# A change to a kernel

A Trainium2 kernel in raw Bass. Each change is traced through the code before it is run; then its result is given, and at the end why.

## The inputs

From the reference program:

~~~python
kernel_name = 'mk_flamingo_gated_d1_seqx_r4_3ae2ac'
~~~

The reference program's inputs, by name, type and shape:

~~~text
x: float32 [8, 512, 256]
ctx_1024: float32 [8, 512, 256]
g_xattn: float32 [1]
g_ffn: float32 [1]
L0_xattn_Wq: float32 [256, 256]
L0_xattn_bq: float32 [256]
L0_xattn_Wk: float32 [256, 256]
L0_xattn_bk: float32 [256]
L0_xattn_Wv: float32 [256, 256]
L0_xattn_bv: float32 [256]
L0_xattn_Wo: float32 [256, 256]
L0_xattn_bo: float32 [256]
L0_ffn_clip_x: float32 [1]
L0_ffn_clip_down: float32 [1]
L0_ffn_w_gate: float32 [704, 256]
L0_ffn_w_up: float32 [704, 256]
L0_ffn_w_down: float32 [256, 704]
~~~

## The kernel

This version passes the check below. Parts that the changes do not touch are left out, as marked.

~~~python
from contextlib import ExitStack
import concourse.bass as bass
from concourse import mybir
F32 = mybir.dt.float32
BF16 = mybir.dt.bfloat16
ALU = mybir.AluOpType
ACT = mybir.ActivationFunctionType
AX = mybir.AxisListType
RMAX = bass.bass_isa.ReduceOp.max
P = 128
B, S, D, H = 8, 512, 256, 16
DK = D // H
NC = S // P
DC = D // P
CT = B * P
BANK = 512
I = 704
IC = (I + P - 1) // P
IL = I - (IC - 1) * P
# ... lines 20 to 23 left out
K_PARTS = (0, 0, 1, 1, 2, 2, 0, 1)
Q_PARTS = (0, 1, 0, 1, 0, 1, 2, 2)
K_WRITTEN = (0, 1, 2, 3, 4)
Q_WRITTEN = (0, 1, 2, 3, 6)
WRITES = len(K_WRITTEN)
K_COPIED = ((5, 4, 1), (6, 0, 1), (7, 2, 1))
Q_COPIED = ((4, 0, 2), (7, 6, 1))
def bcast_rows(vec, n):
    return vec.rearrange("(a n) -> a n", a=1).to_broadcast([P, n])
def add_identity(pool, tile, value, done):
    pool.memset(tile, 0.0).then_inc(done, 1)
    pool.wait_ge(done, 1)
    pool.affine_select(out=tile, in_=tile, compare_op=ALU.not_equal, fill=value, base=0,
                       pattern=[[-1, P]], channel_multiplier=1).then_inc(done, 1)
class Chain:
    def __init__(self, eng, sem):
        self.eng, self.sem, self.n = eng, sem, 0
    def __call__(self, ins):
        self.n += 1
        ins.then_inc(self.sem, 1)
        self.eng.wait_ge(self.sem, self.n)
# ... lines 45 to 88 stand in the diff
        bk_s = sb("bk_s", [P, DC])
        stats = sb("stats", [P, B, 6])
# ... lines 91 to 111 stand in the diff
        UN = 8
        GROUPS = 2 * DC
        START = ((4,), (5,), (6,), (7, 8), (9, 10), (11, 12), (13, 14), (15,))
        def group(c, g):
            return (g // DC, g % DC) if c == 0 else (g % 2, g // 2)
        def turns(c, i):
            if c == 0:
# ... lines 119 to 125 stand in the diff
        with nc.Block() as block:
            @block.sync
            def _(sp):
                def load_ctx(c):
                    sp.dma_start(cb[:, c % 2], c_v[c]).then_inc(c_loaded[c % 2], 16)
# ... lines 131 to 143 stand in the diff
                    sp.dma_start(wrow[:, i * IC:i * IC + IC - 1, :],
# ... lines 145 to 152 stand in the diff
                        load_ctx(c + 2)
                        load_x(c + 2)
                    for g in range(GROUPS):
                        m, dc = group(c, g)
                        u = c * GROUPS + g
                        sp.wait_ge(s["part2_ready"], 2 * (u + 1))
                        sp.wait_ge(s["part3_ready"], 2 * (u + 1))
                        stack, plan, written = ((k_stack, K_PARTS, K_WRITTEN), (q_stack, Q_PARTS, Q_WRITTEN))[m]
                        h0 = dc * (H // DC)
# ... lines 162 to 187 stand in the diff
                    c, w = k // TR, k % TR
                    if w < TR // 2:
                        src = cb
# ... lines 191 to 202 left out
                    dc, bg = w % (TR // 2) // 2, w % 2
                    for j in range(4):
                        last = nc.tensor.transpose(psT[:, k % 2, j * P:(j + 1) * P],
                                                   src[:, c % 2, bg * 4 + j, dc * P:(dc + 1) * P], ident[:])
                    last.then_inc(s["transposed"], 1)
                def project(c, i):
# ... lines 209 to 215 stand in the diff
                        pe.wait_ge(s[copied], (c + 1) * TR // 2)
                    if u >= PSLOTS:
                        pe.wait_ge(s["rest_ready"], u - PSLOTS + 1)
                    for kc in range(DC):
                        last = nc.tensor.matmul(psP[:, u % PSLOTS, :], w_p[:, kc, dc * P:(dc + 1) * P],
# ... lines 221 to 226 stand in the diff
                        pe.wait_ge(s["id_b"], 2)
                    if t >= 2:
                        pe.wait_ge(s["w_stored"], t - 1)
                    else:
                        pe.wait_ge(s["x_copied"], NC * TR // 2)
                    rows = P if t % IC < IC - 1 else IL
# ... lines 233 to 240 left out
                    last.then_inc(s["w_turned"], 1)
                pe.wait_ge(s["id_f"], 2)
                for k in range(TR // 2):
                    turn(k)
                for c in range(NC):
                    for i in range(UN):
                        project(c, i)
                        for k in turns(c, i):
# ... lines 249 to 260 stand in the diff
                def root_of(c):
                    act.wait_ge(s["var_ready"], c + 1)
# ... lines 263 to 270 stand in the diff
                    rows = P if t % IC < IC - 1 else IL
                    if t < 2 * IC:
                        nc.scalar.activation(
                            wT[:, t // IC, :, (t % IC) * P:(t % IC) * P + rows],
                            psT[:, t % 2, :].bitcast(BF16)[:, 0:2 * P].rearrange("p (c n) -> p c n", n=P)[:, :, 0:rows],
                            ACT.Copy).then_inc(s["w_stored"], 1)
                    else:
                        nc.scalar.activation(wd_T[0:rows, t - 2 * IC, :], psT[0:rows, t % 2, :].bitcast(BF16)[:, 0:D],
                                             ACT.Copy).then_inc(s["w_stored"], 1)
                def second_part(u):
                    g, n = u // 2, u % 2
# ... lines 282 to 295 stand in the diff
                        (m, dc), n = group(c, i // 2), i % 2
                        u = c * UN + i
                        g = u // 2
                        bias = (bk_s, bq_s)[m]
                        act.wait_ge(s["projected"], u + 1)
                        if g >= GB and n == 0:
                            act.wait_ge(stacked[g % GB], 16 * WRITES * (g // GB))
                        nc.scalar.activation(parts[:, g % GB, 0, n * BANK:(n + 1) * BANK], psP[:, u % PSLOTS, :],
# ... lines 304 to 310 stand in the diff
                                copy_ctx(k)
# ... lines 312 to 321 stand in the diff
                def variance(c):
                    xc = xb[:, c % 2]
                    dve.wait_ge(x_loaded[c % 2], 16 * (c // 2 + 1))
                    for b in range(B):
                        last = nc.vector.bn_stats(stats[:, b, :], xc[:, b, :])
                    step(last)
                    for b in range(B):
                        last = nc.vector.bn_aggr(mv[:, b, :], stats[:, b, :])
                    step(last)
                    nc.vector.tensor_scalar(ve[:], mv[:, :, 1], EPS, None, ALU.add).then_inc(s["var_ready"], 1)
                def normalise(c):
# ... lines 333 to 343 left out
                def copy_x(k):
                    c, w = k // TR, k % TR - TR // 2
                    if c >= 2 and w == 0:
                        dve.wait_ge(s["projected"], (c - 1) * UN)
# ... lines 348 to 353 stand in the diff
                    regions = [(wrow[:, i * IC:i * IC + IC - 1, :], wrq[:, i * IC:i * IC + IC - 1, :],
                                i * IC, P, IC - 1) for i in range(2)]
                    regions += [(wrow[0:IL, i * IC + IC - 1:(i + 1) * IC, :], wrq[0:IL, i * IC + IC - 1:(i + 1) * IC, :],
# ... lines 357 to 384 left out
                dve.wait_ge(s["b_loaded"], 16 * 2 * DC)
                for c in range(NC):
                    for i in range(UN):
# ... lines 388 to 391 left out
                        if u >= UB:
                            dve.wait_ge(s["part3_ready"], u - UB + 1)
                        nc.vector.scalar_tensor_tensor(
# ... lines 395 to 434 stand in the diff
                def copy_rows(stack, dst, src, n):
# ... lines 436 to 538 stand in the diff
def attend(nc, sem, k_stack, q_stack, out_parts, ffn_small, x_first, keep):
    vpad, shift, ks, qs, out_s = keep["vpad"], keep["shift"], keep["ks"], keep["qs"], keep["out_s"]
    k_loaded, q_loaded, stored = keep["k_loaded"], keep["q_loaded"], keep["stored"]
    HB = B // 2
    STEPS = NC * H
    ALL = NC * STEPS
    LAG = 20
    SLAG = 17
    RING = 22
    PAIRS = H // 2
    QP = P // 2
# ... lines 550 to 557 stand in the diff
        e = sb("e", [P, RING // 2, QP, 2, B, 2])
        pair_sums = sb("pair_sums", [P, QP, PAIRS, 2])
        summed = sb("summed", [P, P])
        recip = sb("recip", [P, 2, P])
        minus, zero_w = keep["minus"], keep["zero_w"]
        ps = [es.enter_context(nc.psum_tensor(f"ps_att{i}", [P, BANK], F32)) for i in range(2)]
        recip_v = es.enter_context(nc.psum_tensor("recip_v", [P, BANK], F32))
        acc = es.enter_context(nc.psum_tensor("acc", [P, 4 * BANK], F32))
        (scored, exped, sum_done, recip_ready, recip_copied, pool_scaled, dve_scaled, multiplied,
         gathered) = (sem(n) for n in ("scored", "exped", "sum_done", "recip_ready",
# ... lines 568 to 571 left out
        def by_pairs(vec, n):
            return vec.rearrange("p (q a i) -> p q a i", a=1, i=2).to_broadcast([P, QP, n, 2])
        with nc.Block() as block:
            @block.sync
# ... lines 576 to 583 stand in the diff
                        nxt = (i + KRING) % STEPS
                        sp.dma_start(ks[:, nxt % KRING, :], k_stack[nxt // H, nxt % H]
                                     ).then_inc(k_loaded[nxt % KRING], 16)
                        if not last and i >= STEPS - H:
# ... lines 588 to 596 stand in the diff
                chunk(NC - 1, False, True)
                wo, bo, *scalars = ffn_small
                sp.dma_start(keep["wo_s"][:], wo.rearrange("(c p) n -> p c n", p=P)).then_inc(keep["small_loaded"], 16)
                sp.dma_start(keep["bo_s"][:], bcast_rows(bo, D)).then_inc(keep["small_loaded"], 16)
                for j, g in enumerate(scalars):
                    sp.dma_start(keep["gates"][:, j:j + 1], bcast_rows(g, 1)).then_inc(keep["small_loaded"], 16)
                sp.wait_ge(scored, 2 * ALL)
                sp.dma_start(keep["x_first"], x_first).then_inc(keep["x_loaded"][0], 16)
                for c in range(NC - 1):
                    sp.wait_ge(stored, 16 * B * (c + 1))
# ... lines 607 to 609 left out
            def _(pe):
                def scores(qc, i, half, waited):
                    kc, h = i // H, i % H
# ... lines 613 to 620 left out
                    for j in range(HB):
                        b = half * HB + j
                        last = nc.tensor.matmul(ps[half][:, j * P:(j + 1) * P], ks[:, i % KRING, b * P:(b + 1) * P],
                                                qs[:, h, b * P:(b + 1) * P], start=False, stop=j == HB - 1,
                                                skip_group_check=True)
# ... lines 626 to 665 left out
            def _(act):
                def gather(done):
                    act.wait_ge(multiplied, done)
                    nc.scalar.activation(out_s[:], acc[:], ACT.Copy).then_inc(gathered, 1)
                def chunk(qc, first):
                    for i in range(STEPS):
                        if not (first and i < RING):
                            act.wait_ge(multiplied, qc * STEPS + (i - RING + 1))
                        for half in range(2):
                            act.wait_ge(scored, qc * (2 * STEPS) + (2 * i + half + 1))
                            nc.scalar.activation(
                                e_at(qc * STEPS + i, half * HB, (half + 1) * HB).rearrange("p q b i -> p b q i"),
# ... lines 678 to 683 stand in the diff
                    chunk(qc, False)
                act.wait_ge(stored, (NC - 1) * 16 * B)
                gather(ALL)
            @block.gpsimd
            def _(pool):
                def chunk(qc, ending):
                    for i in range(STEPS):
                        kc = i // H
# ... lines 692 to 701 left out
            def _(dve):
                def scale(g, ending=False):
                    kc = g % STEPS // H
# ... lines 705 to 744 left out
def ffn(nc, sem, x, out_parts, out, keep):
    wT, wd_T, w_scale, wd_row = keep["wT"], keep["wd_T"], keep["w_scale"], keep["wd_row"]
# ... lines 747 to 750 left out
    PAIRS = B // 2
    with ExitStack() as es:
        def sb(name, shape, dt=F32):
            return es.enter_context(nc.sbuf_tensor(name, shape, dt))
# ... lines 755 to 774 left out
        with ExitStack() as e1:
            def sb1(name, shape, dt=F32):
                return e1.enter_context(nc.sbuf_tensor(name, shape, dt))
# ... lines 778 to 789 left out
                def _(sp):
                    for c in range(NC):
                        if c:
                            sp.dma_start(x2[:, c * B:(c + 1) * B, :], x_v[c]).then_inc(x_loaded[c], 16)
                        else:
                            store_sums(sp, out_parts[NC - 1:NC], keep["out_s"], keep["stored"])
                        if c == 1:
                            sp.wait_ge(keep["stored"], 16 * B * NC)
                            sp.dma_start(oT[:, NC - 1], out_parts[NC - 1].rearrange("(m p) b q -> p m (b q)", p=P)
                                         ).then_inc(keep["o_loaded"][NC - 1], 16)
# ... lines 800 to 834 left out
                    def root_of(c):
                        act.wait_ge(s["var_ready"], c + 1)
                        t = slice(c * B, (c + 1) * B)
                        nc.scalar.activation(root[:, t], ve[:, t], ACT.Sqrt).then_inc(s["root_ready"], 1)
# ... lines 839 to 867 left out
                    def variance(c):
                        for t in range(c * B, (c + 1) * B):
                            ins = nc.vector.bn_aggr(mv[:, t, :], stats[:, t, :])
                        step(ins)
                        t = slice(c * B, (c + 1) * B)
                        nc.vector.tensor_scalar(ve[:, t], mv[:, t, 1], EPS, None, ALU.add).then_inc(s["var_ready"], 1)
# ... lines 874 to 917 left out
        GB, UB, SB = 2, 4, 5
# ... lines 919 to 1062 left out
        with ExitStack() as e3:
# ... lines 1064 to 1066 left out
            with nc.Block() as block:
                @block.scalar
                def _(act):
                    def rounds(n):
                        nc.scalar.activation(hs[:, n], hs[:, n], ACT.Copy, scale=h_scale[:, 2:3], bias=MAGIC
                                             ).then_inc(s["h_rounded"], 1)
                    for n in range(NB):
                        rounds(n)
                        act.wait_ge(s["h_rounded"], n + 1)
                        if n >= 2:
                            act.wait_ge(s["down_ready"], n - 1)
                        nc.scalar.activation(hq[:, n % 2, DVE_H:IC], hs[:, n, DVE_H:IC], ACT.Copy, bias=-MAGIC
                                             ).then_inc(s["hq_act"], 1)
# ... lines 1080 to 1114 left out
                def _(pe):
                    for n in range(NB):
                        pe.wait_ge(s["hq_ready"], n + 1)
                        if n >= 4:
                            pe.wait_ge(s["down_used"], 2 * (n - 3))
                        for t in range(TB):
                            for j in range(IC):
                                rows = P if j < IC - 1 else IL
                                last = nc.tensor.matmul(psD[:, n % 4, t * D:(t + 1) * D], hq[0:rows, n % 2, j, t * P:(t + 1) * P],
                                                        wd_T[0:rows, j, :], start=j == 0, stop=j == IC - 1)
                        last.then_inc(s["down_ready"], 1)
                @block.sync
                def _(sp):
                    for n in range(NB):
                        for half in range(2):
                            sp.wait_ge(s["sum_ready"], 2 * n + half + 1)
                            c, b0 = n * TB // B, n * TB % B + 2 * half
                            t = n * TB + 2 * half
                            sp.dma_start(o_v[c, :, b0:b0 + 2, :], xn[:, t:t + 2, :]).then_inc(written, 16)
                    sp.wait_ge(written, 16 * 2 * NB)
def flamingo_block(nc, x, ctx_in, g_x, g_f, wq, bq, wk, bk, wv, bv, wo, bo, clip_x, clip_d, wg, wu, wd, out):
    k_stack = nc.dram_tensor("k_stack", [NC, H, P, CT], BF16, kind="Internal").ap()
    q_stack = nc.dram_tensor("q_stack", [NC, H, P, CT], BF16, kind="Internal").ap()
    out_parts = nc.dram_tensor("out_parts", [NC, D, B, P], F32, kind="Internal").ap()
    with ExitStack() as ctx:
        def sem(name):
# ... lines 1141 to 1146 stand in the diff
        for name, size in sizes:
            piece[name] = arena[:, at:at + size]
            at += size
        assert at <= NT // TB * IC * BANK
        tokens = piece["qs"].rearrange("p (m i b d) -> p m i b d", m=2, i=2, d=D)
        keep = {
# ... lines 1153 to 1155 left out
            "wd_row": sb("wd_row", [P, D], F32),
# ... lines 1157 to 1161 left out
            "qs": piece["qs"].bitcast(BF16).rearrange("p (h x) -> p h x", h=H),
            "out_s": piece["out_s"],
            "xb": tokens[:, 0], "cb": tokens[:, 1],
# ... lines 1165 to 1170 stand in the diff
            "o_loaded": [sem(f"o_loaded{c}") for c in range(NC)],
            "small_loaded": sem("small_loaded"),
            "x_first": piece["ks"].rearrange("p (b d) -> p b d", d=D),
            "x_loaded": [sem(f"x_again{c}") for c in range(NC)],
            "stored": sem("stored"),
        }
        with ExitStack() as att:
# ... lines 1178 to 1193 stand in the diff
_INS = ["x", "ctx_1024", "g_xattn", "g_ffn", "L0_xattn_Wq", "L0_xattn_bq", "L0_xattn_Wk", "L0_xattn_bk",
        "L0_xattn_Wv", "L0_xattn_bv", "L0_xattn_Wo", "L0_xattn_bo", "L0_ffn_clip_x", "L0_ffn_clip_down",
# ... lines 1196 to 1211 left out
~~~

## The check

Each version is built for the chip and then run in the instruction-level simulator with its race detector on. The run must end, and the outputs must be finite and agree with the reference within bounds. A version can fail by a data race, a semaphore race, a deadlock, NaN or inf, wrong values, a read of memory that it has not written, or a refusal by the build. The simulator fills memory that was never written with NaN and refuses most reads of bytes that still belong to an earlier tile.

## Change 1, to the kernel above

~~~diff
--- before.py
+++ after.py
@@ -45,44 +45,37 @@
 KRING = 4
 NT = NC * B
 TB = 4
-V_LEN = (H // 2) * 3 * DK
 GB = 3
-LANES = 2
-HALF = P // LANES
-def load_pair(sp, hp, k_stack, q_stack, k_head, q_head, loaded):
-    for j in range(LANES):
-        rows = slice(j * HALF, (j + 1) * HALF)
-        for head, stack in ((k_head, k_stack), (q_head, q_stack)):
-            sp.dma_start(head[rows, hp % 2], stack[:, hp * LANES + j, 0:HALF, :].rearrange("c p x -> p c x")
-                         ).then_inc(loaded[hp % 2], 16)
+HALF = P // 2
+HEAD_LOADED = 16 * 4
+def load_head(sp, h, k_stack, q_stack, k_dst, q_dst, loaded):
+    for j in range(2):
+        for dst, stack in ((k_dst, k_stack), (q_dst, q_stack)):
+            sp.dma_start(dst[j * HALF:(j + 1) * HALF], stack[:, h, 0:HALF, :].rearrange("c p x -> p c x")
+                         ).then_inc(loaded, 16)
 def prepare(nc, sem, x, ctx_in, wq, bq, wk, bk, wv, bv, wg, wu, wd, k_stack, q_stack, keep):
     wT, wd_T, w_scale, wd_row = keep["wT"], keep["wd_T"], keep["w_scale"], keep["wd_row"]
-    cT, ones, stacked, vpad = keep["cT"], keep["ones"], keep["stacked"], keep["vpad"]
+    stacked, vpad, xb, cb, drow, drq = (keep[n] for n in ("stacked", "vpad", "xb", "cb", "drow", "drq"))
     x_v = x.rearrange("b (c p) d -> c p b d", p=P)
     c_v = ctx_in.rearrange("b (c p) d -> c p b d", p=P)
-    UB = 3
-    spare = vpad.rearrange("p c b n -> p (c b n)")
-    at = [0]
-    def from_spare(n):
-        at[0] += n
-        return spare[:, at[0] - n:at[0]]
-    wrow = from_spare(2 * IC * D).rearrange("p (c n) -> p c n", n=D)
-    wrq = from_spare(IC * D).bitcast(BF16).rearrange("p (c n) -> p c n", n=D)
-    wk_s = from_spare(DC * D).rearrange("p (c n) -> p c n", n=D)
-    wq_s = from_spare(DC * D).rearrange("p (c n) -> p c n", n=D)
-    rest = from_spare(UB * BANK).rearrange("p (u n) -> p u n", n=BANK)
-    LATE = 20
-    assert at[0] <= LATE * V_LEN
-    at[0] = LATE * V_LEN
-    parts = from_spare(GB * 3 * CT // 2).bitcast(BF16).rearrange("p (g r n) -> p g r n", r=3, n=CT)
+    UB, PSLOTS = 3, 4
     with ExitStack() as es:
         def sb(name, shape, dt=F32):
             return es.enter_context(nc.sbuf_tensor(name, shape, dt))
         ident = sb("ident", [P, P])
         ident_b = sb("ident_b", [P, P], BF16)
         diag = sb("diag", [P, DC, P])
-        xb, cb = keep["xb"], keep["cb"]
+        ones = sb("ones", [P, P])
         xT = sb("xT", [P, 2, DC, CT])
+        cT = sb("cT", [P, 2, DC, CT])
+        wq_s = sb("wq_s", [P, DC, D])
+        wk_s = sb("wk_s", [P, DC, D])
+        wv_s = sb("wv_s", [P, DC, D])
+        bv_s = sb("bv_s", [P, D])
+        rest = sb("rest", [P, UB, BANK])
+        parts = sb("parts", [P, GB, 3, CT], BF16)
+        wrow = sb("wrow", [P, 2 * IC, D])
+        wrq = sb("wrq", [P, 2 * IC, D], BF16)
         wq_p = sb("wq_p", [P, DC, D])
         wk_p = sb("wk_p", [P, DC, D])
         bq_s = sb("bq_s", [P, DC])
@@ -91,21 +84,19 @@
         mv = sb("mv", [P, B, 2])
         ve = sb("ve", [P, B])
         root = sb("root", [P, B])
+        warm = sb("warm", [P, B])
         rstd = sb("rstd", [P, B])
         tmp = sb("tmp", [P, B])
-        drow = keep["drow"]
-        drq = keep["drq"]
         w_max = sb("w_max", [P, 2 * IC + DC])
         w_inv = sb("w_inv", [P, 2 * IC + DC])
         psT = es.enter_context(nc.psum_tensor("psT", [P, 2, BANK], F32))
-        psP = es.enter_context(nc.psum_tensor("psP", [P, 5, BANK], F32))
-        psW = es.enter_context(nc.psum_tensor("psW", [P, BANK], F32))
-        PSLOTS = 5
+        psP = es.enter_context(nc.psum_tensor("psP", [P, PSLOTS, BANK], F32))
+        psV = es.enter_context(nc.psum_tensor("psV", [P, 2, BANK], F32))
         s = {n: sem(n) for n in (
-            "wk_loaded", "wq_loaded", "b_loaded", "ffn_w_loaded", "id_f", "id_b", "ones_set", "var_ready", "root_ready",
+            "wk_loaded", "wq_loaded", "b_loaded", "v_w_loaded", "ffn_w_loaded", "v_projected", "v_stored", "id_f", "id_b", "ones_set", "var_ready", "root_ready",
             "xn_ready", "transposed", "c_copied", "x_copied", "projected", "part1_ready", "rest_ready",
             "part2_ready", "part3_ready", "chain", "w_quantised", "w_turned",
-            "w_stored", "diag_set", "wd_row_ready", "w_chain", "w_permuted")}
+            "w_stored", "diag_set", "wd_row_ready", "w_chain", "w_permuted", "minus_set", "zeros_set", "v_zeroed", "warmed")}
         x_loaded = [sem(f"x_loaded{i}") for i in range(2)]
         c_loaded = [sem(f"c_loaded{i}") for i in range(2)]
         TR = 2 * DC * 2
@@ -119,7 +110,13 @@
                 return START[i]
             return ((c + 1) * TR + i,) if c + 1 < NC else ()
         def weight_turns(c, i):
-            return range(2 * i, 2 * i + 2) if c + 1 == NC else ()
+            if c + 1 < NC:
+                return ()
+            return range(2 * i, 2 * i + 2) if i + 1 < UN else range(2 * i, 3 * IC)
+        def v_turn(c, i):
+            if c == 0 and i < B // 2:
+                return i
+            return B // 2 + i // 2 if c == 1 and i % 2 else None
         def written_before(u):
             for i in range(GB):
                 yield i, 16 * WRITES * len(range(i, u, GB))
@@ -131,13 +128,15 @@
                 def load_x(c):
                     sp.dma_start(xb[:, c % 2], x_v[c]).then_inc(x_loaded[c % 2], 16)
                 load_ctx(0)
-                sp.dma_start(wk_s, wk.rearrange("(c p) n -> p c n", p=P)).then_inc(s["wk_loaded"], 16)
+                sp.dma_start(wk_s[:], wk.rearrange("(c p) n -> p c n", p=P)).then_inc(s["wk_loaded"], 16)
                 load_x(0)
-                sp.dma_start(wq_s, wq.rearrange("(c p) n -> p c n", p=P)).then_inc(s["wq_loaded"], 16)
+                sp.dma_start(wq_s[:], wq.rearrange("(c p) n -> p c n", p=P)).then_inc(s["wq_loaded"], 16)
                 for dst, src in ((bk_s, bk), (bq_s, bq)):
                     for dc in range(DC):
                         sp.dma_start(dst[:, dc:dc + 1], src[dc * P:(dc + 1) * P].rearrange("(h d o) -> d h o", d=DK, o=1),
                                      allow_slow_non_contiguous=True).then_inc(s["b_loaded"], 16)
+                sp.dma_start(wv_s[:], wv.rearrange("(c p) n -> p c n", p=P)).then_inc(s["v_w_loaded"], 16)
+                sp.dma_start(bv_s[:], bcast_rows(bv, D)).then_inc(s["v_w_loaded"], 16)
                 load_ctx(1)
                 load_x(1)
                 for i, w in enumerate((wg, wu)):
@@ -145,8 +144,6 @@
                                  w[0:(IC - 1) * P, :].rearrange("(c p) n -> p c n", p=P)).then_inc(s["ffn_w_loaded"], 16)
                     sp.dma_start(wrow[0:IL, i * IC + IC - 1, :], w[(IC - 1) * P:I, :]).then_inc(s["ffn_w_loaded"], 16)
                 sp.dma_start(drow, wd.rearrange("(c p) n -> p c n", p=P)).then_inc(s["ffn_w_loaded"], 16)
-                sp.dma_start(keep["wv_s"][:], wv.rearrange("(c p) n -> p c n", p=P)).then_inc(keep["v_weights_loaded"], 16)
-                sp.dma_start(keep["bv_s"][:], bcast_rows(bv, D)).then_inc(keep["v_weights_loaded"], 16)
                 for c in range(NC):
                     if c + 2 < NC:
                         sp.wait_ge(s["transposed"], TR * (c + 1))
@@ -162,26 +159,27 @@
                         for r in written:
                             sp.dma_start(stack[c, h0:h0 + H // DC, r * DK:(r + 1) * DK, :].rearrange("h d x -> d h x"),
                                          parts[:, u % GB, plan[r], :]).then_inc(stacked[u % GB], 16)
-                        if u == NC * GROUPS - 2:
-                            for i, count in written_before(u):
-                                sp.wait_ge(stacked[i], count)
-                            load_pair(sp, 0, k_stack, q_stack, keep["k_head"], keep["q_head"], keep["head_loaded"])
-                load_pair(sp, 1, k_stack, q_stack, keep["k_head"], keep["q_head"], keep["head_loaded"])
+                for i, count in written_before(NC * GROUPS - 2):
+                    sp.wait_ge(stacked[i], count)
+                sp.wait_ge(s["w_turned"], 3 * IC)
+                load_head(sp, 0, k_stack, q_stack, keep["k_first"], keep["q_first"], keep["first_loaded"])
+                for i in range(GB):
+                    sp.wait_ge(stacked[i], 16 * WRITES * len(range(i, NC * 2 * DC, GB)))
             @block.gpsimd
             def _(pool):
+                pool.memset(ones[:], 1.0).then_inc(s["ones_set"], 1)
                 add_identity(pool, ident[:], 1.0, s["id_f"])
                 add_identity(pool, ident_b[:], 1.0, s["id_b"])
-                pool.memset(ones[:], 1.0).then_inc(s["ones_set"], 1)
+                add_identity(pool, keep["minus"][:], -0.5, s["minus_set"])
+                pool.memset(keep["zero_w"][:], 0.0).then_inc(s["zeros_set"], 1)
                 for u in range(NC * UN):
                     g, n = u // 2, u % 2
                     col = slice(n * BANK, (n + 1) * BANK)
                     pool.wait_ge(s["part2_ready"], u + 1)
                     nc.gpsimd.tensor_tensor(parts[:, g % GB, 2, col], rest[:, u % UB, :], parts[:, g % GB, 1, col],
                                             ALU.subtract).then_inc(s["part3_ready"], 1)
-                pool.wait_ge(s["part3_ready"], NC * UN)
-                pool.wait_ge(s["w_turned"], 3 * IC)
-                pool.memset(spare[:, 0:LATE * V_LEN].rearrange("p (r e d) -> p r e d", e=3, d=DK)[:, :, 1, :], 0.0
-                            ).then_inc(keep["v_zeroed"], 1)
+                pool.memset(vpad.rearrange("p c b (r e d) -> p (c b r) e d", e=3, d=DK)[:, :, 1, :], 0.0
+                            ).then_inc(s["v_zeroed"], 1)
             @block.tensor
             def _(pe):
                 def turn(k):
@@ -209,7 +207,7 @@
                     (m, dc), n = group(c, i // 2), i % 2
                     u = c * UN + i
                     w_p, copied = ((wk_p, "c_copied"), (wq_p, "x_copied"))[m]
-                    aT = cT[:, c] if m == 0 else xT[:, c % 2]
+                    aT = (cT, xT)[m][:, c % 2]
                     if n == 0:
                         if c == 0:
                             pe.wait_ge(s["w_permuted"], m + 1)
@@ -221,6 +219,19 @@
                                                 aT[:, kc, n * BANK:(n + 1) * BANK],
                                                 start=kc == 0, stop=kc == DC - 1)
                     last.then_inc(s["projected"], 1)
+                def project_v(v):
+                    c, b2 = v // (B // 2), v % (B // 2)
+                    if v == 0:
+                        pe.wait_ge(s["v_w_loaded"], 32)
+                    if v >= 2:
+                        pe.wait_ge(s["v_stored"], v - 1)
+                    for j in range(2):
+                        b = 2 * b2 + j
+                        for kc in range(DC):
+                            last = nc.tensor.matmul(psV[:, v % 2, j * D:(j + 1) * D],
+                                                    cT[:, c % 2, kc, b * P:(b + 1) * P], wv_s[:, kc, :],
+                                                    start=kc == 0, stop=kc == DC - 1)
+                    last.then_inc(s["v_projected"], 1)
                 def turn_weights(t):
                     if t == 0:
                         pe.wait_ge(s["w_quantised"], 1)
@@ -249,12 +260,15 @@
                             turn(k)
                         for t in weight_turns(c, i):
                             turn_weights(t)
-                for t in range(2 * UN, 3 * IC):
-                    turn_weights(t)
+                        if v_turn(c, i) is not None:
+                            project_v(v_turn(c, i))
+                for v in range(B, NC * B // 2):
+                    project_v(v)
                 pe.wait_ge(s["diag_set"], 1)
                 pe.wait_ge(s["ones_set"], 1)
+                pe.wait_ge(s["w_stored"], 3 * IC)
                 for dc in range(DC):
-                    last = nc.tensor.matmul(psW[:, dc * P:(dc + 1) * P], ones[:], diag[:, dc, :], start=True, stop=True)
+                    last = nc.tensor.matmul(psT[:, 0, dc * P:(dc + 1) * P], ones[:], diag[:, dc, :], start=True, stop=True)
                 last.then_inc(s["wd_row_ready"], 1)
             @block.scalar
             def _(act):
@@ -263,8 +277,11 @@
                     nc.scalar.activation(root[:], ve[:], ACT.Sqrt).then_inc(s["root_ready"], 1)
                 def copy_ctx(k):
                     c, w = k // TR, k % TR
+                    if c >= 2 and w == 0:
+                        act.wait_ge(s["projected"], (c - 1) * UN)
+                        act.wait_ge(s["v_projected"], (c - 1) * B // 2)
                     act.wait_ge(s["transposed"], k + 1)
-                    nc.scalar.activation(cT[:, c, w // 2, (w % 2) * BANK:(w % 2 + 1) * BANK],
+                    nc.scalar.activation(cT[:, c % 2, w // 2, (w % 2) * BANK:(w % 2 + 1) * BANK],
                                          psT[:, k % 2, :], ACT.Copy).then_inc(s["c_copied"], 1)
                 def store_weights(t):
                     act.wait_ge(s["w_turned"], t + 1)
@@ -282,14 +299,17 @@
                     act.wait_ge(s["rest_ready"], u + 1)
                     nc.scalar.activation(parts[:, g % GB, 1, n * BANK:(n + 1) * BANK], rest[:, u % UB, :],
                                          ACT.Copy).then_inc(s["part2_ready"], 1)
+                act.wait_ge(s["ones_set"], 1)
+                nc.scalar.activation(warm[:], ones[:, 0:B], ACT.Sqrt).then_inc(s["warmed"], 1)
                 for w_p, w_s, loaded in ((wk_p, wk_s, "wk_loaded"), (wq_p, wq_s, "wq_loaded")):
                     act.wait_ge(s[loaded], 16)
                     nc.scalar.activation(w_p[:].rearrange("p c (e d h) -> p (c e) d h", e=DC, d=DK),
-                                         w_s.rearrange("p c (e h d) -> p (c e) d h", e=DC, d=DK),
+                                         w_s[:].rearrange("p c (e h d) -> p (c e) d h", e=DC, d=DK),
                                          ACT.Copy).then_inc(s["w_permuted"], 1)
                 for k in range(TR // 2):
                     copy_ctx(k)
-                root_of(0)
+                    if k == 0:
+                        root_of(0)
                 act.wait_ge(s["b_loaded"], 16 * 2 * DC)
                 for c in range(NC):
                     for i in range(UN):
@@ -304,7 +324,7 @@
                                              ACT.Identity, bias=bias[:, dc:dc + 1]).then_inc(s["part1_ready"], 1)
                         if u:
                             second_part(u - 1)
-                        if i == 1 and c + 1 < NC:
+                        if i == (1 if c else 4) and c + 1 < NC:
                             root_of(c + 1)
                         for k in turns(c, i):
                             if k % TR < TR // 2:
@@ -312,10 +332,8 @@
                         for t in weight_turns(c, i):
                             store_weights(t)
                 second_part(NC * UN - 1)
-                for t in range(2 * UN, 3 * IC):
-                    store_weights(t)
                 act.wait_ge(s["wd_row_ready"], 1)
-                nc.scalar.activation(wd_row[:], psW[:, 0:D], ACT.Copy).then_inc(s["w_stored"], 1)
+                nc.scalar.activation(wd_row[:], psT[:, 0, 0:D], ACT.Copy).then_inc(s["w_stored"], 1)
             @block.vector
             def _(dve):
                 step = Chain(dve, s["chain"])
@@ -348,6 +366,17 @@
                     dve.wait_ge(s["transposed"], k + 1)
                     nc.vector.tensor_copy(xT[:, c % 2, w // 2, (w % 2) * BANK:(w % 2 + 1) * BANK],
                                           psT[:, k % 2, :]).then_inc(s["x_copied"], 1)
+                def store_v(v):
+                    c, b2 = v // (B // 2), v % (B // 2)
+                    dve.wait_ge(s["v_projected"], v + 1)
+                    if v == 0:
+                        dve.wait_ge(s["v_w_loaded"], 32)
+                    for j in range(2):
+                        last = nc.vector.tensor_tensor(
+                            vpad[:, c, 2 * b2 + j, :].rearrange("p (r e d) -> p r e d", e=3, d=DK)[:, :, 0:3:2, :],
+                            psV[:, v % 2, j * D:(j + 1) * D].rearrange("p (r e d) -> p r e d", e=2, d=DK),
+                            bv_s[:].rearrange("p (r e d) -> p r e d", e=2, d=DK), ALU.add)
+                    last.then_inc(s["v_stored"], 1)
                 def weight_steps():
                     wstep = Chain(dve, s["w_chain"])
                     dve.wait_ge(s["ffn_w_loaded"], 16 * 5)
@@ -395,40 +424,41 @@
                             out=rest[:, u % UB, :], in0=psP[:, u % PSLOTS, :], scalar=(bk_s, bq_s)[m][:, dc:dc + 1],
                             in1=parts[:, g % GB, 0, n * BANK:(n + 1) * BANK], op0=ALU.add, op1=ALU.subtract
                         ).then_inc(s["rest_ready"], 1)
-                        if i == 0 and c + 1 < NC:
-                            variance(c + 1)
-                        if i == 2 and c + 1 < NC:
-                            normalise(c + 1)
                         for k in turns(c, i):
                             if k % TR >= TR // 2:
                                 copy_x(k)
+                        if v_turn(c, i) is not None:
+                            store_v(v_turn(c, i))
+                        if i == (0 if c else 3) and c + 1 < NC:
+                            variance(c + 1)
+                        if i == (2 if c else 4) and c + 1 < NC:
+                            normalise(c + 1)
                         if c >= 1:
                             next(pieces, None)
                 for _ in pieces:
                     pass
+                for v in range(B, NC * B // 2):
+                    store_v(v)
 def maxima(nc, sem, k_stack, q_stack, keep):
-    shift, stacked, loaded = keep["shift"], keep["stacked"], keep["head_loaded"]
-    k_head, q_head, cT, vpad = keep["k_head"], keep["q_head"], keep["cT"], keep["vpad"]
-    wv_s, bv_s, ones = keep["wv_s"], keep["bv_s"], keep["ones"]
-    PAIRS = H // LANES
-    GROUPS = PAIRS * B
+    shift, stacked = keep["shift"], keep["stacked"]
+    LANES = 2
+    GROUPS = B // LANES
+    UNITS = GROUPS * NC
     RING = 2
     COPIED = NC - 1
-    V_UNITS = NC * B // 2
-    V_EVERY = GROUPS // V_UNITS
-    LATE = 20
-    def v_unit(g):
-        return g // V_EVERY if g % V_EVERY == 1 else None
     with ExitStack() as es:
+        k_head = es.enter_context(nc.sbuf_tensor("k_head", [P, 2, NC, CT], BF16))
+        q_head = es.enter_context(nc.sbuf_tensor("q_head", [P, 2, NC, CT], BF16))
         copies = es.enter_context(nc.sbuf_tensor("copies", [P, RING, COPIED, LANES * S], BF16))
         high = es.enter_context(nc.sbuf_tensor("high", [P, NC, LANES * S], BF16))
-        ps_copy = es.enter_context(nc.psum_tensor("ps_copy", [P, 2, LANES * S], F32))
-        ps_direct = es.enter_context(nc.psum_tensor("ps_direct", [P, LANES * S], F32))
-        psV = es.enter_context(nc.psum_tensor("psV", [P, 2, BANK], F32))
-        (to_copy, to_max, copied, updated, high_set, folded, v_projected, v_stored, rows_copied, minus_set,
-         zeros_set) = (sem(n) for n in (
-             "max_to_copy", "max_to_max", "max_copied", "max_updated", "high_set", "max_folded", "v_projected",
-             "v_stored", "rows_copied", "minus_set", "zeros_set"))
+        ps = es.enter_context(nc.psum_tensor("ps_max", [P, NC, LANES * S], F32))
+        loaded = [sem(f"head_loaded{i}") for i in range(2)]
+        scored, copied, updated, high_set, folded, rows_copied = (
+            sem(n) for n in ("max_scored", "max_copied", "max_updated", "high_set", "max_folded", "rows_copied"))
+        def k_of(h):
+            return k_head[:, h % 2] if h else keep["k_first"]
+        def q_of(h):
+            return q_head[:, h % 2] if h else keep["q_first"]
         with nc.Block() as block:
             @block.sync
             def _(sp):
@@ -436,103 +466,65 @@
                     sp.dma_start(stack[:, :, dst * DK:(dst + n) * DK, :].rearrange("c h d x -> (c h) (d x)"),
                                  stack[:, :, src * DK:(src + n) * DK, :].rearrange("c h d x -> (c h) (d x)")
                                  ).then_inc(rows_copied, 16)
-                for i in range(GB):
-                    sp.wait_ge(stacked[i], 16 * WRITES * len(range(i, NC * 2 * DC, GB)))
                 later = [(k_stack, *rows) for rows in K_COPIED] + [(q_stack, *rows) for rows in Q_COPIED]
-                copy_rows(*later[0])
-                for hp in range(2, PAIRS):
-                    sp.wait_ge(to_max, (hp - 1) * B)
-                    load_pair(sp, hp, k_stack, q_stack, k_head, q_head, loaded)
-                    if hp - 1 < len(later):
-                        copy_rows(*later[hp - 1])
+                for h in range(1, H):
+                    if h >= 3:
+                        sp.wait_ge(scored, (h - 1) * UNITS)
+                    load_head(sp, h, k_stack, q_stack, k_of(h), q_of(h), loaded[h % 2])
+                    if 2 <= h < 2 + len(later):
+                        copy_rows(*later[h - 2])
                 sp.wait_ge(rows_copied, 16 * len(later))
                 for h in range(H):
                     if h < KRING:
                         sp.dma_start(keep["ks"][:, h, :], k_stack[0, h]).then_inc(keep["k_loaded"][h], 16)
                     sp.dma_start(keep["qs"][:, h, :], q_stack[0, h]).then_inc(keep["q_loaded"][h], 16)
-            @block.gpsimd
-            def _(pool):
-                for i in range(GB):
-                    pool.wait_ge(stacked[i], 16 * WRITES * len(range(i, NC * 2 * DC, GB)))
-                pool.memset(vpad.rearrange("p c b n -> p (c b n)")[:, LATE * V_LEN:].rearrange(
-                    "p (r e d) -> p r e d", e=3, d=DK)[:, :, 1, :], 0.0).then_inc(keep["v_zeroed"], 1)
-                add_identity(pool, keep["minus"][:], -1.0, minus_set)
-                pool.memset(keep["zero_w"][:], 0.0).then_inc(zeros_set, 1)
             @block.tensor
             def _(pe):
-                def tile(dst, hp, b, kc):
-                    for j in range(LANES):
-                        rows = slice(j * HALF, (j + 1) * HALF)
-                        last = nc.tensor.matmul(
-                            dst[:, j * S:(j + 1) * S], k_head[rows, hp % 2, kc, b * P:(b + 1) * P],
-                            q_head[rows, hp % 2].rearrange("p c (b q) -> p c b q", q=P)[:, :, b, :], start=True, stop=True)
-                    return last
-                def project_v(v):
-                    c, b2 = v // (B // 2), v % (B // 2)
-                    if v == 0:
-                        pe.wait_ge(keep["v_weights_loaded"], 32)
-                    if v >= 2:
-                        pe.wait_ge(v_stored, v - 1)
-                    nc.tensor.matmul(psV[:, v % 2, :], ones[0:1, :], bv_s[0:1, :].rearrange("p (a n) -> p a n", a=1)
-                                     .to_broadcast([1, 2, D]), start=True, stop=False, skip_group_check=True)
-                    for j in range(2):
-                        b = 2 * b2 + j
-                        for kc in range(DC):
-                            last = nc.tensor.matmul(psV[:, v % 2, j * D:(j + 1) * D], cT[:, c, kc, b * P:(b + 1) * P],
-                                                    wv_s[:, kc, :], start=False, stop=kc == DC - 1, skip_group_check=True)
-                    last.then_inc(v_projected, 1)
-                for g in range(GROUPS):
-                    hp, b = g // B, g % B
-                    if b == 0:
-                        pe.wait_ge(loaded[hp % 2], (hp // 2 + 1) * 16 * 2 * LANES)
-                    for kc in range(COPIED):
-                        a = g * COPIED + kc
-                        if a >= 2:
-                            pe.wait_ge(copied, a - 1)
-                        tile(ps_copy[:, a % 2, :], hp, b, kc).then_inc(to_copy, 1)
-                    if g:
-                        pe.wait_ge(updated, 2 * g - 1)
-                    tile(ps_direct, hp, b, COPIED).then_inc(to_max, 1)
-                    if v_unit(g) is not None:
-                        project_v(v_unit(g))
+                for g in range(H * GROUPS):
+                    h, bp = g // GROUPS, g % GROUPS
+                    if h == 0:
+                        if bp == 0:
+                            pe.wait_ge(keep["first_loaded"], HEAD_LOADED)
+                    elif bp == 0:
+                        pe.wait_ge(loaded[h % 2], (h + 1) // 2 * HEAD_LOADED if h % 2 else h // 2 * HEAD_LOADED)
+                    for kc in range(NC):
+                        if g and kc == COPIED:
+                            pe.wait_ge(updated, g * 2 - 1)
+                        elif g:
+                            pe.wait_ge(copied, g * COPIED + (kc + 1 - COPIED))
+                        for j in range(LANES):
+                            b = bp * LANES + j
+                            last = nc.tensor.matmul(
+                                ps[:, kc, j * S:(j + 1) * S], k_of(h)[:, kc, b * P:(b + 1) * P],
+                                q_of(h).rearrange("p c (b q) -> p c b q", q=P)[:, :, b, :], start=True, stop=True)
+                        last.then_inc(scored, 1)
             @block.scalar
             def _(act):
-                def store_v(v):
-                    c, b2 = v // (B // 2), v % (B // 2)
-                    if v == 0:
-                        act.wait_ge(keep["v_zeroed"], 2)
-                    act.wait_ge(v_projected, v + 1)
-                    nc.scalar.activation(
-                        vpad[:, c, 2 * b2:2 * b2 + 2, :].rearrange("p b (r e d) -> p (b r) e d", e=3, d=DK)[:, :, 0:3:2, :],
-                        psV[:, v % 2, :].rearrange("p (r e d) -> p r e d", e=2, d=DK), ACT.Copy).then_inc(v_stored, 1)
-                for g in range(GROUPS):
+                for g in range(H * GROUPS):
                     if g >= RING:
                         act.wait_ge(updated, 2 * (g - RING) + 2)
                     for kc in range(COPIED):
-                        a = g * COPIED + kc
-                        act.wait_ge(to_copy, a + 1)
-                        nc.scalar.activation(copies[:, g % RING, kc, :], ps_copy[:, a % 2, :], ACT.Copy).then_inc(copied, 1)
-                    if g >= 1 and v_unit(g - 1) is not None:
-                        store_v(v_unit(g - 1))
+                        act.wait_ge(scored, g * NC + (kc + 1))
+                        nc.scalar.activation(copies[:, g % RING, kc, :], ps[:, kc, :], ACT.Copy).then_inc(copied, 1)
             @block.vector
             def _(dve):
                 nc.vector.memset(high[:], LOWEST).then_inc(high_set, 1)
                 dve.wait_ge(high_set, 1)
-                for g in range(GROUPS):
+                for g in range(H * GROUPS):
                     if g:
                         dve.wait_ge(updated, 2 * g - 1)
-                    dve.wait_ge(to_max, g + 1)
-                    nc.vector.tensor_tensor(high[:, COPIED, :], ps_direct[:], high[:, COPIED, :], ALU.max
+                    dve.wait_ge(scored, g * NC + NC)
+                    nc.vector.tensor_tensor(high[:, COPIED, :], ps[:, COPIED, :], high[:, COPIED, :], ALU.max
                                             ).then_inc(updated, 1)
                     if g:
                         dve.wait_ge(updated, 2 * g)
                     dve.wait_ge(copied, (g + 1) * COPIED)
                     nc.vector.tensor_tensor(high[:, 0:COPIED, :], copies[:, g % RING], high[:, 0:COPIED, :], ALU.max
                                             ).then_inc(updated, 1)
-                dve.wait_ge(updated, 2 * GROUPS)
+                dve.wait_ge(updated, 2 * GROUPS * H)
                 nc.vector.tensor_tensor(shift[:], high[:, :, 0:S], high[:, :, S:2 * S], ALU.max).then_inc(folded, 1)
-def store_sums(sp, rows_out, out_s, stored):
-    for b in range(B):
+def store_sums(sp, rows_out, out_s, stored, some=range(B)):
+    for b in some:
         rows = slice(32 * (b % (B // 2)), 32 * (b % (B // 2) + 1))
         sp.dma_start(rows_out[:, :, b, :].rearrange("a (r p) q -> p (a r) q", p=32),
                      out_s[rows, :].rearrange("p (r b q) -> p r b q", b=2, q=P)[:, :, b // (B // 2), :]).then_inc(stored, 16)
@@ -550,8 +542,8 @@
     def pool_share(i, ending):
         i %= STEPS
         if ending and i >= STEPS - H:
-            return 3 if i < STEPS - H // 2 else 2
-        return 6 if i % 2 else 5
+            return 2 if i % 4 == 3 else 3
+        return 7 if i % 2 else 6
     with ExitStack() as es:
         def sb(name, shape, dt=F32):
             return es.enter_context(nc.sbuf_tensor(name, shape, dt))
@@ -576,8 +568,8 @@
             def _(sp):
                 def chunk(qc, first, last):
                     for i in range(STEPS):
-                        if i == LAG + 2 and not first:
-                            store(qc - 1)
+                        if LAG + 2 <= i < LAG + 2 + B and not first:
+                            store(qc - 1, i - LAG - 2)
                         if last and i + KRING >= STEPS:
                             continue
                         sp.wait_ge(scored, qc * (2 * STEPS) + (2 * i + 2))
@@ -588,9 +580,10 @@
                             h = i % H
                             sp.dma_start(qs[:, h, :], q_stack[bass.ds(qc + 1, 1), h].rearrange("a p x -> (a p) x")
                                          ).then_inc(q_loaded[h], 16)
-                def store(qc):
-                    sp.wait_ge(gathered, qc + 1)
-                    store_sums(sp, out_parts[bass.ds(qc, 1)], out_s, stored)
+                def store(qc, b):
+                    if b == 0:
+                        sp.wait_ge(gathered, qc + 1)
+                    store_sums(sp, out_parts[bass.ds(qc, 1)], out_s, stored, (b,))
                 chunk(0, True, False)
                 for qc in range(1, NC - 1):
                     chunk(qc, False, False)
@@ -678,6 +671,8 @@
                                 ps[half][:].rearrange("p (b q i) -> p b q i", b=HB, i=2), ACT.Exp,
                                 scale=DK ** -0.5).then_inc(exped, 1)
                         if i == LAG - 1 and not first:
+                            if qc >= 2:
+                                act.wait_ge(stored, 16 * B * (qc - 1))
                             gather(qc * STEPS)
                 chunk(0, True)
                 for qc in range(1, NC):
@@ -1141,6 +1136,7 @@
             return ctx.enter_context(nc.semaphore(name))
         def sb(name, shape, dt):
             return ctx.enter_context(nc.sbuf_tensor(name, shape, dt))
+        V_LEN = (H // 2) * 3 * DK
         sizes = (("qs", H * CT // 2), ("vpad", NC * B * V_LEN), ("ks", KRING * CT // 2), ("out_s", 4 * BANK))
         arena = sb("arena", [P, NT // TB * IC * BANK], F32)
         at, piece = 0, {}
@@ -1165,6 +1161,8 @@
             "drow": piece["out_s"][:, 0:DC * I].rearrange("p (c n) -> p c n", n=I),
             "drq": piece["ks"].bitcast(BF16)[:, 0:DC * I].rearrange("p (c n) -> p c n", n=I),
             "oT": piece["qs"].rearrange("p (c m x) -> p c m x", c=NC, m=DC),
+            "k_first": piece["ks"].bitcast(BF16).rearrange("p (c x) -> p c x", c=NC),
+            "q_first": piece["out_s"].bitcast(BF16).rearrange("p (c x) -> p c x", c=NC),
             "hs": arena[:].rearrange("p (n j x) -> p n j x", j=IC, x=BANK),
             "k_loaded": [sem(f"k_loaded{i}") for i in range(KRING)],
             "q_loaded": [sem(f"q_loaded{h}") for h in range(H)],
@@ -1178,16 +1176,10 @@
             keep["shift"] = att.enter_context(nc.sbuf_tensor("shift", [P, NC, S], BF16))
             keep["minus"] = att.enter_context(nc.sbuf_tensor("minus", [P, P], BF16))
             keep["zero_w"] = att.enter_context(nc.sbuf_tensor("zero_w", [P, P], BF16))
-            with ExitStack() as first:
-                for name, shape, dt in (("cT", [P, NC, DC, CT], F32), ("wv_s", [P, DC, D], F32), ("bv_s", [P, D], F32),
-                                        ("ones", [P, P], F32), ("k_head", [P, 2, NC, CT], BF16),
-                                        ("q_head", [P, 2, NC, CT], BF16)):
-                    keep[name] = first.enter_context(nc.sbuf_tensor(name, shape, dt))
-                keep["stacked"] = [sem(f"stacked{i}") for i in range(GB)]
-                keep["head_loaded"] = [sem(f"head_loaded{i}") for i in range(2)]
-                keep["v_weights_loaded"], keep["v_zeroed"] = sem("v_weights_loaded"), sem("v_zeroed")
-                prepare(nc, sem, x, ctx_in, wq, bq, wk, bk, wv, bv, wg, wu, wd, k_stack, q_stack, keep)
-                maxima(nc, sem, k_stack, q_stack, keep)
+            keep["stacked"] = [sem(f"stacked{i}") for i in range(GB)]
+            keep["first_loaded"] = sem("first_loaded")
+            prepare(nc, sem, x, ctx_in, wq, bq, wk, bk, wv, bv, wg, wu, wd, k_stack, q_stack, keep)
+            maxima(nc, sem, k_stack, q_stack, keep)
             attend(nc, sem, k_stack, q_stack, out_parts, (wo, bo, g_x, g_f, clip_x, clip_d),
                    x[:, 0:P, :].rearrange("b p d -> p b d"), keep)
         ffn(nc, sem, x, out_parts, out, keep)
~~~

### Trace

1. The diff in order.
 - Module names: `V_LEN` and `LANES` leave module level; `load_head` replaces `load_pair`.
 - `prepare` buffers: `wrow`, `wrq`, `wk_s`, `wq_s`, `rest` and `parts` leave `vpad` for their own SBUF. `cT` shrinks to two slots. `ones`, `wv_s`, `bv_s` and `warm` move in.
 - `prepare` PSUM: `psP` has 4 banks, `psV` 2, `psW` is gone.
 - V projection moves into `prepare` (PE `project_v`, DVE `store_v`), with `variance`, `normalise` and `root_of` at new points.
 - Sync preloads head 0 into `k_first` (over `ks`) and `q_first` (over `out_s`).
 - Pool sets `minus` to -0.5, and zeroes `vpad` with no waiter.
 - `maxima`: one head at a time, two batches as lanes, 8-bank `ps`.
 - `attend`: new `pool_share`, one store per step, a `stored` wait before `gather`.

2. Space. The printed tensors of `prepare` now total about 90,000 bytes per partition: `xT` and `cT` 32,768, `parts` 18,432, `wrow` 12,288, `wrq` 6,144, `rest` 6,144, five weight buffers 10,240, the rest small. Before, `first` held 69,120 and `prepare` about 22,900, so this phase shrank by about 2 KB. `maxima` needs 32,768 + 12,288 + 8,192, less than before. PSUM is 2+4+2 banks in `prepare`, and 4 × 1024 × 4 bytes = 8 banks in `maxima`. It fits.

3. Does -0.5 change the shift? `load_head` puts the same 64 stack rows into partitions 0-63 and 64-127, and the matmul contracts all 128, so the score doubles. -0.5 × 2x equals the old -1 × x, and doubling is exact in bf16. `high` is still a maximum over heads and batches at `[key, kc, query]`. The values agree.

4. Head 0 load. `written_before(14)` gives 400, 400, 320. Both u=14 (slot 2) and u=15 (slot 0) have been issued by then. Can their increments meet the wait early? ACT waits `stacked[g % GB]` for `80 * (g // GB)`: 320 before part 1 of u=14, 400 before u=15. Sync issues those stores only after `part3_ready`, which follows. Slot 1 has no later store. So no mixed count. Chunk 3's dc=0 units are u=12 and 13, so head 0 is fully in DRAM.

5. Who still uses the destination bytes? `drow` lies in `out_s`, `drq` in `ks`. PE turns weights only after `w_quantised`, and Sync waits `w_turned` 18. The piece order inside the DVE weight steps is left out, though a single `w_quantised` is awaited at t=0, so quantising should precede it. Sizes: 2048 fp32 = 4096 bf16 = 4 × 1024. PE waits `first_loaded` for 64, four DMAs of 16.

6. `maxima` ring. h=1 goes to slot 1, h=2 to slot 0; h=3 waits `scored` 32, heads 0 and 1 done (16 each). PE waits: h=1 64, h=2 64, h=3 128, h=15 512. At most one load per semaphore is in flight ahead of its reader. For g=1, kc=0 waits `copied` 1, kc=2 waits 3, kc=3 waits `updated` 1, each the release of that bank pair by its one reader. Readers of kc 0-2 (ACT) and kc 3 (DVE) never share a bank. The final `ks` loads follow `scored` 224, so head 0's reads are over. `copy_rows` runs for h=2..6, five copies, into rows 64 and up, while loads read rows 0-63.

7. `cT` with two slots. Chunk 2's first copy waits `projected` 8 and `v_projected` 4; chunk 3's waits 16 and 8. V units 0-3 run in chunk 0, 4-7 at odd i of chunk 1, 8-15 after the loops, where chunks 2 and 3 occupy slots 0 and 1. `project(c, 0)` waits for the context copies before any `project_v` of that chunk. No overwrite precedes a read.

8. Could the engines deadlock in chunk 0? DVE at i=3 does the `rest` step, `copy_x(7)`, `store_v(3)`, `variance(1)`. ACT at i=4 runs part 1 and `second_part(3)`, then `root_of(1)`. DVE at i=4 normalises. PE first needs normalised x at `turn(12)`, i=5. PE's `project_v(3)` waits `v_stored` 2, given at DVE i=1. Chunks 1 and 2: variance at i=0, root at 1, normalise at 2, x turns from i=4. At the end, PE's unit 10 waits `v_stored` 9, which DVE reaches after its pieces. ACT's early `root_of(0)` needs only DVE work on x. No cycle in the printed waits.

9. `psV`: unit v waits `v_stored` v-1, so unit v-2 has left the bank. The two column groups in one bank each finish before the next `start`; the Trainium skill's PSUM page says `first_mm` clears bits, not data. `store_v` has one PSUM and one SBUF input, which is legal.

10. Does the Pool memset of `vpad` race with `store_v`? The memset writes only e=1; `store_v` writes e=0 and 2. Byte sets are disjoint and together cover every row, and the block ends before `attend` reads.

11. `wd_row` now goes through `psT` bank 0. PE waits `w_stored` 18, ACT's last read, and t<2 already waited for all x copies. Weight turns at i=7 are 14-17, matching ACT's `store_weights`. `warm` reads `ones` after `ones_set`.

12. `attend`. Stores go at i=22..29, eight batches; the first waits `gathered`. ACT at qc=2 waits `stored` 128, at qc=3 256; the sums issued by then are exactly those. `pool_share` gives 6 or 7, or 2 or 3 at the end. Its users are left out; if B=8 is what is split, DVE keeps at least one batch.

13. Weighing. No fault is certain or visible. The riskiest new access is head 0's DMA over `drow` and `drq`, closed by `sp.wait_ge(s["w_turned"], 3 * IC)`. Unseen users of `pool_share` and of removed names remain a small risk. The forecast is a pass.

Verdict before the run: it passes the check (chance of passing: 82 in 100).

### Result

The version passed the check. It also gave the right result on a Trainium2 chip.

## Why change 1 passed

A near version failed with a data race:

~~~text
RaceCondition: Single-core race (core 0)
WRITE(high) without proper synchronization with prior op READ(parts) that updates stacked0 to 448, but this WRITE only waited on stacked0 >= 400. The prior op is SDMA packets on HWDGE queue of SP (qSPDynamicHW) engines 0,1,2,3,4,5,6,7,8,9,10,11,12,13,14,15 (#98 on engine 0).
Prior Instruction I-184 :  SP DMACopy out=[dt.bfloat16@q_stack_set+7372800:[[1024, 16], [131072, 8], [1, 1024]]] in=[dt.bfloat16@parts_set:[[9216, 128], [1, 1], [1, 1024]]] queue=qSPDynamicHW mode=Copy oob_is_err=True cce_op=AluOpType.bypass single_packet=False ant_dge_precooked=False  update:S[stacked0]+=16
[cut]
~~~

From that version to this one:

~~~diff
--- before.py
+++ after.py
@@ -164,4 +164,6 @@
                 sp.wait_ge(s["w_turned"], 3 * IC)
                 load_head(sp, 0, k_stack, q_stack, keep["k_first"], keep["q_first"], keep["first_loaded"])
+                for i in range(GB):
+                    sp.wait_ge(stacked[i], 16 * WRITES * len(range(i, NC * 2 * DC, GB)))
             @block.gpsimd
             def _(pool):
@@ -465,6 +467,4 @@
                                  stack[:, :, src * DK:(src + n) * DK, :].rearrange("c h d x -> (c h) (d x)")
                                  ).then_inc(rows_copied, 16)
-                for i in range(GB):
-                    sp.wait_ge(stacked[i], 16 * WRITES * len(range(i, NC * 2 * DC, GB)))
                 later = [(k_stack, *rows) for rows in K_COPIED] + [(q_stack, *rows) for rows in Q_COPIED]
                 for h in range(1, H):
~~~

The fragile place is the hand-over of SBUF from `prepare` to `maxima`. The change gives `parts` its own allocation in `prepare`'s `ExitStack`; when that closes, `maxima` may allocate over the bytes. Unit u=15 uses slot 0 of `parts` and its five stores are issued last.

The waits before `load_head` come from `written_before(14)`: 400, 400 and 320. Slot 0 holds u=0, 3, 6, 9, 12 and 15, so its full count is 480. In the passing version the loop `sp.wait_ge(stacked[i], 16 * WRITES * len(range(i, NC * 2 * DC, GB)))` ends `prepare`'s sync stream with 480, 400 and 400, so the block cannot end while a store still reads `parts`.

The near version had that loop in `maxima`'s sync stream. There it held back only the later DMAs of that queue, not the DVE line `nc.vector.memset(high[:], LOWEST)`, likely the WRITE(high) reported. The message fits: "only waited on stacked0 >= 400", against a read that takes it to 448, the third of u=15's stores (400 + 48); offset 7372800 is chunk 3, head 8, row 32.

The rule, from the message and the code: a compute engine may write over a buffer only after the DMAs reading it have completed, which their full completion count shows here. The Trainium skill's DMA page likewise makes the full semaphore count the sign of completion. In the kernel before the change `parts` lay in `vpad`, and Pool waited for the full counts before its memset there.

The trace in hindsight. The forecast was right. The real risk was not closed, though: step 1 leaves out the added final `stacked` loop, and no step asks what `maxima` allocates over `parts` while u=15's stores are in flight. Step 4 correctly finds 400, 400, 320 but uses them only for head 0 and for mixed counts; step 13 names another access as the riskiest. Step 5 rested on the left-out order of the weight pieces, and step 12 on the left-out users of `pool_share`; the pass settles both for the simulator, and the correct chip result agrees for this run.

To carry over. When a change moves a DMA source into a scope whose SBUF the next phase reuses, check that the full completion count is awaited before the old phase's block ends, not on one queue of the next block where other engines can write first.
